# A change to a kernel

A Trainium2 kernel in raw Bass. Each change is traced through the code before it is run; then its result is given, and at the end why.

## The inputs

From the reference program:

~~~python
kernel_name = 'mk_decoder_postln_d1_seqx_r8_f8f59e'
~~~

The reference program's inputs, by name, type and shape:

~~~text
x: float32 [16, 100, 128]
ctx_1024: float32 [16, 1444, 128]
fside_Bx16_0: float32 [16, 16]
L0_attn_g_norm: float32 [128]
L0_attn_w_qkv: float32 [128, 384]
L0_attn_b_qkv: float32 [384]
L0_attn_w_proj: float32 [128, 128]
L0_attn_b_proj: float32 [128]
L0_xattn_ln1_w: float32 [128]
L0_xattn_ln1_b: float32 [128]
L0_xattn_ln2_w: float32 [128]
L0_xattn_ln2_b: float32 [128]
L0_xattn_Wq: float32 [128, 1024]
L0_xattn_Wkv: float32 [128, 2048]
L0_xattn_Wout: float32 [1024, 128]
L0_ffn_w_q: float32 [128, 2048]
L0_ffn_bn_gamma: float32 [2048]
L0_ffn_bn_beta: float32 [2048]
L0_ffn_keys: float32 [8, 32, 2, 128]
L0_ffn_down_embed: float32 [1024, 128]
L0_ffn_up_embed: float32 [1024, 128]
~~~

## The kernel

This version passes the check below. Parts that the changes do not touch are left out, as marked.

~~~python
from contextlib import ExitStack
import concourse.bass as bass
from concourse import mybir
F32 = mybir.dt.float32
F16 = mybir.dt.float16
BF16 = mybir.dt.bfloat16
U32 = mybir.dt.uint32
ALU = mybir.AluOpType
ACT = mybir.ActivationFunctionType
AX_X = mybir.AxisListType.X
P = 128
B, S, D = 16, 100, 128
NT = B * S
G = 4
NG = B // G
T = 1444
TF = T // P
TR = T - TF * P
NTILE = TF + 1
H, DH = 16, 64
HQ = H * S
PW = NTILE * P
NM = (HQ + P - 1) // P
LN3 = 1.0986122886681098
ATT_SCALE = LN3 / float(D) ** 0.5
EPS_RMS, EPS = 1e-6, 1e-5
QA_SCALE = 64.0
HEADROOM = 6.0
FH, KEYS, KD, NE = 8, 32, 128, 1024
NB = 2 * FH
def front(nc, a, m, ps):
    with ExitStack() as ctx:
        def sb(name, shape, dt=F32):
            return ctx.enter_context(nc.sbuf_tensor(name, shape, dt))
        def sem(name):
            return ctx.enter_context(nc.semaphore(name))
# ... lines 37 to 50 left out
        qa = sq_all
        ms = sb("ms", [S, B])
        rr = sb("rr", [S, B])
        xr = sb("xr", [S, B, D])
        x2b = sb("x2b", [S, B, D])
        hT = sb("hT", [D, NT])
        rot_a = sb("rot_a", [D, G, S])
        rot_b = sb("rot_b", [D, G, S])
        qT = sb("qT", [D, NT])
        kT = sb("kT", [D, NT])
        v_sb = sb("v_sb", [S, B, D])
        mx = sb("mx", [S, B])
        nb = sb("nb", [S, B])
        rs = sb("rs", [S, B])
# ... lines 65 to 88 left out
        ident, ident16, nhalf = m["ident"], m["ident16"], m["nhalf"]
# ... lines 90 to 123 left out
        def _(sp):
            sp.dma_start(x_tok[:, :, :], a["x"].rearrange("b s d -> s b d")).then_inc(ld_x, 16)
            sp.dma_start(w_qkv[:, :], a["L0_attn_w_qkv"]).then_inc(ld_att, 16)
            context_load(sp, cx, a, first)
            for n in range(2):
                for half in range(2):
                    src = n * D + (1 - half) * (D // 2)
                    dst = n * D + half * (D // 2)
                    sp.dma_start(w_swap[:, dst:dst + D // 2],
                                 a["L0_attn_w_qkv"][:, src:src + D // 2]).then_inc(ld_att, 16)
                    sp.dma_start(b_swap[half * (D // 2):(half + 1) * (D // 2), n:n + 1],
                                 a["L0_attn_b_qkv"][src:src + D // 2, :]).then_inc(ld_att, 16)
            for n in range(3):
                sp.dma_start(b_qkv[:, n:n + 1], a["L0_attn_b_qkv"][n * D:(n + 1) * D, :]).then_inc(ld_att, 16)
            sp.dma_start(g_col[:, :], a["L0_attn_g_norm"]).then_inc(ld_att, 16)
            sp.dma_start(cos_t[:, :], a["cos_t"]).then_inc(ld_att, 16)
            sp.dma_start(sin_t[:, :], a["sin_t"]).then_inc(ld_att, 16)
            sp.dma_start(w_proj[:, :], a["L0_attn_w_proj"]).then_inc(ld_att, 16)
            sp.dma_start(bp_row[:, :], a["L0_attn_b_proj"].rearrange("d a -> a d").to_broadcast([S, D])).then_inc(ld_att, 16)
            sp.dma_start(w2_col[:, :], a["L0_xattn_ln2_w"]).then_inc(ld_att, 16)
            sp.dma_start(b2_col[:, :], a["L0_xattn_ln2_b"]).then_inc(ld_att, 16)
            ld = [(wk_t, a["wk_t"].rearrange("(h c) d -> c h d", c=DH)),
                  (wq_t, a["wq_t"].rearrange("(h c) d -> c h d", c=DH)),
                  (wv_t, a["wv_t"].rearrange("(h c) d -> c h d", c=DH)),
                  (wout, a["L0_xattn_Wout"].rearrange("(h c) n -> c h n", c=DH))]
            sp.dma_start(w1_row[:, :], a["L0_xattn_ln1_w"].rearrange("d a -> a d").to_broadcast([DH, D])).then_inc(ld_fold, 16)
            sp.dma_start(b1_row[:, :], a["L0_xattn_ln1_b"].rearrange("d a -> a d").to_broadcast([DH, D])).then_inc(ld_fold, 16)
            for dst, src in ld:
                sp.dma_start(dst[:, :, :], src).then_inc(ld_fold, 16)
            sp.dma_start(side[:, :, :].rearrange("p b h -> p (b h)"),
                         a["fside_Bx16_0"].rearrange("b h -> (b h)").rearrange("(a n) -> a n", a=1).to_broadcast([D, B * H])).then_inc(ld_side, 16)
            context_load(sp, cx, a, first.next())
        LD_ATT, LD_FOLD = 16 * 19, 16 * 6
# ... lines 157 to 421 left out
    def __init__(self, i, off):
        self.i, self.off = i, off
# ... lines 424 to 455 left out
    src = a["ctx_1024"][bass.ds(bt.index(), 1), :, :].rearrange("a t d -> (a t) d")
# ... lines 457 to 494 left out
        ins = dve.tensor_scalar(c.xh[0:r, n, 1:D], c.raw[bt.par][0:r, n, 1:D], c.cmv[bt.par][0:r, n, 0:1],
                                c.crs[bt.par][0:r, n:n + 1], ALU.subtract, ALU.mult)
# ... lines 497 to 511 left out
LAG = 4
RING = 6
E_BUF, P_BUF, N_BUF = 2, 3, 4
LAST = HQ - (NM - 1) * P
GT = 4
GROUPS = -(-NM // GT)
ALL_TILES = B * NM
POOL_LO = (0, 3, 4, 7)
Q_SLOTS, FIRST_Q_SLOTS = (1, 6, 9, 10), (5, 6, 9, 10)
Y_SLOTS = (8, 12, NM, NM + 3, NM + 4, NM + 5)
Y_HEADS = tuple(tuple(range(h, min(h + 3, H))) for h in range(0, H, 3))
DRAIN = LAG + 3
STAT_SLOTS = (1, 4, 5, 7)
NORM_SLOTS = (9, 10, 11)
# ... lines 526 to 547 left out
JOBS = [j for t in range(-1, ALL_TILES + DRAIN) for j in jobs_of(t)]
# ... lines 549 to 554 left out
def group_number(t):
    return t // NM * GROUPS + t % NM // GT
def cross(nc, a, m, ps):
    with ExitStack() as ctx:
        def sb(name, shape, dt=F32):
            return ctx.enter_context(nc.sbuf_tensor(name, shape, dt))
        def sem(name):
            return ctx.enter_context(nc.semaphore(name))
        nhalf = m["nhalf"]
        w2h, sc1, kb, x1, x2 = m["w2h"], m["sc1"], m["kb"], m["x1"], m["x2"]
# ... lines 565 to 579 left out
        cx = m["context"]
        xa_hi, xa_lo, xh_done, xa_hi_done, xa_lo_done, pv_done, dve_waited = (
            cx.xa_hi, cx.xa_lo, cx.xh_done, cx.xa_hi_done, cx.xa_lo_done, cx.pv_done, cx.dve_waited)
        pad_done, cur_done = sem("pad_done"), sem("cur_done")
        q_hi_done, q_lo_done = sem("q_hi_done"), sem("q_lo_done")
        job_rdy, q_taken, y_taken = sem("job_rdy"), sem("q_taken"), sem("y_taken")
        s_rdy, max_done, bias_done = sem("s_rdy"), sem("max_done"), sem("bias_done")
# ... lines 587 to 589 left out
        u_done, y_chain, y_norm, y_rstd = (sem(n) for n in ("u_done", "y_chain", "y_norm", "y_rstd"))
# ... lines 591 to 599 left out
        def _(sp):
# ... lines 601 to 624 left out
            for t in range(ALL_TILES):
# ... lines 626 to 628 left out
                if i == 0 and b + 3 < B:
                    sp.wait_ge(xh_done, b + 2)
                    context_load(sp, cx, a, Batch(None, b + 3))
                if i == 5 and b + 1 < B:
                    turn_context(b + 1, 0, xa_hi_done)
                if i == 6 and b + 1 < B:
                    turn_context(b + 1, 1, xa_lo_done)
        @block.gpsimd
        def _(pool):
# ... lines 638 to 642 left out
            def queries_lo(b, g):
                cols = slice(g * 4 * S, (g + 1) * 4 * S)
                pool.wait_ge(q_hi_done, 4 * b + g + 1)
                if b >= 2:
                    pool.wait_ge(s_rdy, NM * (b - 1))
                pool.tensor_tensor(out=q_lo[b % 2][:, cols], in0=q32[:, cols], in1=q_hi[b % 2][:, cols],
                                   op=ALU.subtract).then_inc(q_lo_done, 1)
            def low_half(t):
# ... lines 651 to 654 left out
                pool.tensor_tensor(out=p[t % P_BUF][rows, 1, 0:T], in0=e32[t % E_BUF][rows, :], in1=p[t % P_BUF][rows, 0, 0:T],
                                   op=ALU.subtract).then_inc(lo_pool, 1)
            def y_rstd_pow(b):
                pool.wait_ge(y_norm, 4 * b + 3)
                pool.tensor_tensor(out=yrs[:, :], in0=yve[:, :], in1=nhalf[0:S, 0:1], op=ALU.pow).then_inc(y_rstd, 1)
            current(0)
            for k in range(P_BUF):
                pool.memset(p[k][:, :, T:PW], 0.0).then_inc(pad_done, 1)
            queries_lo(0, 0)
            context_rstd(pool, cx, nhalf, Batch(None, 1))
            for t in range(ALL_TILES + DRAIN):
# ... lines 666 to 673 left out
                        queries_lo(of, g)
                    elif g == len(Y_SLOTS) - 1:
                        y_rstd_pow(of)
                if i == 8 and b + 2 < B:
                    context_rstd(pool, cx, nhalf, Batch(None, b + 2))
                if i in NORM_SLOTS and b + 2 < B:
                    context_norm(pool, cx, Batch(None, b + 2), NORM_SLOTS.index(i))
# ... lines 681 to 860 left out
STEP_TOK = 2 * P
NSTEP = -(-NT // STEP_TOK)
PAD = P + 4
def step_shape(i):
    left = NT - i * STEP_TOK
    return (2, P) if left >= STEP_TOK else (-(-left // P), min(left, P))
def ffn(nc, a, m, ps, out):
    with ExitStack() as ctx, ExitStack() as early:
        def sb(name, shape, dt=F32, until=ctx):
            return until.enter_context(nc.sbuf_tensor(name, shape, dt))
        def sem(name):
            return ctx.enter_context(nc.semaphore(name))
        ident, nhalf, x2 = m["ident"], m["nhalf"], m["x2"]
        NC = NE // P
        K8 = 8
        HK = FH * K8
        QP = 32
        f_down, f_up = sb("f_down", [D, NE]), sb("f_up", [P, NC, D])
        x2T, xcT = sb("x2T", [D, NT]), sb("xcT", [D, NT])
        sim_w, sim_c = sb("sim_w", [D, NB * KEYS]), sb("sim_c", [P, NB * KEYS], BF16)
        ones_b = sb("ones_b", [P, P], BF16)
        off8 = sb("off8", [P, 1])
        iota_w = sb("iota_w", [P, P, P], F16)
        iota_c, iota_j = sb("iota_c", [P, 2 * NC, P], F16), sb("iota_j", [P, K8, K8], F16)
        simb = sb("simb", [P, 2, NB, KEYS])
        top, idx, idxf = sb("top", [P, 2, NB, K8]), sb("idx", [P, 2, NB, K8], U32), sb("idxf", [P, 2, NB, K8], F16)
# ... lines 887 to 900 left out
        wgt = sb("wgt", [P, NC, 2 * P])
        ost = sb("ost", [P, 2, D])
        fst, fmv, fve, frs, fnm = sb("fst", [P, 2, 6]), sb("fmv", [P, 2, 2]), sb("fve", [P, 2]), sb("frs", [P, 2]), sb("fnm", [P, 2])
        f_wq, f_wqt = sb("f_wq", [D, NB * KD], until=early), sb("f_wqt", [KD, NB, D], until=early)
        f_keys = sb("f_keys", [KD, NB, KEYS], until=early)
        f_gam, f_bet = sb("f_gam", [KD, NB], until=early), sb("f_bet", [KD, NB], until=early)
        xct = sb("xct", [S, B, D], until=early)
        msum, mean = sb("msum", [D, NG], until=early), sb("mean", [D, 1], until=early)
        cov, cw = sb("cov", [D, D], until=early), sb("cw", [KD, NB, D], until=early)
        var, vrs, gain = (sb(n, [KD, NB], until=early) for n in ("var", "vrs", "gain"))
        kscaled = sb("kscaled", [KD, NB, KEYS], until=early)
        c_rest, c_part = sb("c_rest", [1, 2, NB * KEYS], until=early), sb("c_part", [1, 2, NB * KEYS], BF16, until=early)
        iota_i, iota_f = sb("iota_i", [P, P], mybir.dt.int32, until=early), sb("iota_f", [P, P], until=early)
        early.close()
        oneh = sb("oneh", [P, P, PAD], F16)
        f_ld, f_waited = sem("f_ld"), sem("f_waited")
        fc_done, x2T_ps, x2T_done, mean_done, xcT_done = (sem(n) for n in ("fc_done", "x2T_ps", "x2T_done", "mean_done", "xcT_done"))
        xct_ps, xct_done, cov_ps, cov_done = (sem(n) for n in ("xct_ps", "xct_done", "cov_ps", "cov_done"))
        cw_ps, cw_done, var_done, vrs_done, gain_done = (sem(n) for n in ("cw_ps", "cw_done", "var_done", "vrs_done", "gain_done"))
        simc_ps, simc_hi, simc_rest, simc_done = (sem(n) for n in ("simc_ps", "simc_hi", "simc_rest", "simc_done"))
        simw_ps, simw_done, wide_done = sem("simw_ps"), sem("simw_done"), sem("wide_done")
        sim_ps, sim_done, top_done, comb_done, best_done = (sem(n) for n in ("sim_ps", "sim_done", "top_done", "comb_done", "best_done"))
        dsc_done, esc_done, pick, sel_done, selT_ps, selT_done = (sem(n) for n in ("dsc_done", "esc_done", "pick", "sel_done", "selT_ps", "selT_done"))
        wlo_done, oneh_done, g_ps, g_done, y_ps, z_done, z_rstd, fnm_done, o_done, out_done = (
            sem("f" + n) for n in ("wlo_done", "oneh_done", "g_ps", "g_done", "y_ps", "z_done", "z_rstd", "nm_done", "o_done", "out_done"))
        h_ps, gel_done = sem("h_ps"), sem("gel_done")
        wide_idx, soft_done = sem("wide_idx"), sem("soft_done")
        block = ctx.enter_context(nc.Block())
        def cols(i):
            nh, w = step_shape(i)
            return slice(i * STEP_TOK, i * STEP_TOK + nh * w)
        def groups(i):
            return step_shape(i)[1] // QP
# ... lines 934 to 936 left out
            return v.rearrange("p (a s) -> p a s", a=nh)
        @block.sync
        def _(sp):
            for dst, src in ((f_wq[:, :], a["L0_ffn_w_q"]),
                             (f_wqt[:, 0:FH, :], a["ffn_wq_t"][0:FH * KD, :].rearrange("(n e) d -> e n d", e=KD)),
                             (f_wqt[:, FH:NB, :], a["ffn_wq_t"][FH * KD:NB * KD, :].rearrange("(n e) d -> e n d", e=KD)),
                             (f_keys[:, :, :], a["ffn_keys_t"].rearrange("e s h k -> e (s h) k")),
                             (f_gam[:, :], a["L0_ffn_bn_gamma"]),
                             (f_bet[:, :], a["L0_ffn_bn_beta"]),
                             (f_down[:, :], a["ffn_down_t"]),
                             (f_up[:, :, :], a["L0_ffn_up_embed"].rearrange("(c e) d -> e c d", e=P))):
                sp.dma_start(dst, src).then_inc(f_ld, 16)
            flat = out.rearrange("b s d -> (b s) d")
            for i in range(NSTEP):
                nh, w = step_shape(i)
                sp.wait_ge(o_done, i + 1)
                sp.dma_start(flat[cols(i), :].rearrange("(a s) d -> s a d", a=nh), ost[0:w, 0:nh, :]).then_inc(out_done, 16)
            sp.wait_ge(out_done, 16 * NSTEP)
        @block.gpsimd
        def _(pool):
            pool.iota(iota_i[:, :], pattern=[[1, P]], base=0, channel_multiplier=0).then_inc(fc_done, 1)
            pool.memset(ones_b[:, :], 1.0).then_inc(fc_done, 1)
            pool.memset(sim_c[:, :], 0.0).then_inc(fc_done, 1)
            pool.memset(off8[:, :], 0.0).then_inc(fc_done, 1)
            pool.wait_ge(fc_done, 4)
            pool.memset(off8[HK:P, :], float(NC)).then_inc(fc_done, 1)
            pool.wait_ge(fc_done, 5)
            pool.tensor_copy(iota_f[:, :], iota_i[:, :]).then_inc(fc_done, 1)
            pool.wait_ge(var_done, 3)
            pool.tensor_tensor(out=vrs[:, :], in0=var[:, :], in1=nhalf[:, 0:NB], op=ALU.pow).then_inc(vrs_done, 1)
            def combine(i):
                nh, w = step_shape(i)
                pool.wait_ge(top_done, 2 * i + 1)
                if i:
                    pool.wait_ge(best_done, 2 * i)
# ... lines 972 to 986 left out
            norm_rstd(NSTEP - 1)
        @block.scalar
        def _(act):
            for k in range(NG):
                act.wait_ge(x2T_ps, k + 1)
                act.activation(x2T[:, k * G * S:(k + 1) * G * S], ps[:, k, 0:G * S], ACT.Copy,
                               accum_out=msum[:, k:k + 1]).then_inc(x2T_done, 1)
            act.wait_ge(fc_done, 6)
            act.wait_ge(simc_ps, 1)
            act.activation(sim_c[0:1, :], ps[0:1, 6, :], ACT.Copy).then_inc(simc_hi, 1)
            for k in range(NG):
                act.wait_ge(xct_ps, k + 1)
                act.activation(xct[:, k * G:(k + 1) * G, :], ps[0:S, 4 + k % 2, :].rearrange("s (b d) -> s b d", b=G), ACT.Copy).then_inc(xct_done, 1)
            act.wait_ge(cov_ps, 1)
            act.activation(cov[:, :], ps[:, 0, 0:D], ACT.Copy, scale=1.0 / NT).then_inc(cov_done, 1)
            act.activation(iota_w[:, :, :], iota_f[:, :].rearrange("p (e a) -> p e a", a=1).to_broadcast([P, P, P]), ACT.Copy)
            act.activation(iota_c[:, :, :], iota_f[:, 0:2 * NC].rearrange("p (e a) -> p e a", a=1).to_broadcast([P, 2 * NC, P]), ACT.Copy)
            act.activation(iota_j[:, :, :], iota_f[:, 0:K8].rearrange("p (j a) -> p j a", a=1).to_broadcast([P, K8, K8]),
                           ACT.Copy).then_inc(wide_done, 1)
            act.wait_ge(simc_rest, 4)
            act.activation(sim_c[32:33, :], c_part[0:1, 0, :], ACT.Copy)
            act.activation(sim_c[64:65, :], c_part[0:1, 1, :], ACT.Copy).then_inc(simc_done, 1)
            act.wait_ge(simw_ps, 1)
            act.activation(sim_w[:, :], ps[:, 5, :], ACT.Copy).then_inc(simw_done, 1)
            def sims_out(i):
                nh, w = step_shape(i)
                act.wait_ge(sim_ps, i + 1)
                if i:
                    act.wait_ge(top_done, 2 * i)
                act.activation(simb[0:w, 0:nh, :, :].rearrange("s a n k -> s a (n k)"), ps[0:w, 0:nh, :], ACT.Copy).then_inc(sim_done, 1)
            def hidden(i, r):
                nh, w = step_shape(i)
                act.wait_ge(h_ps, 2 * i + r + 1)
                if r == 0 and i >= 2:
                    act.wait_ge(g_done, group_number(i - 1, 0))
                act.activation(gel[i % 2][:, 4 * r:4 * r + 4, 0:nh * w].rearrange("e (b c) s -> e b c s", b=2),
                               ps[:, 2:4, :].rearrange("e b (c s) -> e b c s", c=2)[:, :, :, 0:nh * w],
                               ACT.Gelu_apprx_tanh).then_inc(gel_done, 1)
# ... lines 1025 to 1036 left out
                    ins = act.activation(ost[0:w, hf, :], ps[0:w, 7, hf * D:(hf + 1) * D], ACT.Identity,
                                         bias=fnm[0:w, hf:hf + 1], scale=frs[0:w, hf:hf + 1])
                ins.then_inc(o_done, 1)
            sims_out(0)
            for i in range(NSTEP):
                nh, w = step_shape(i)
                j = nh * HK
# ... lines 1044 to 1059 left out
            last_norm(NSTEP - 1)
        @block.vector
        def _(dve):
            dve.wait_ge(x2T_done, NG)
            dve.tensor_reduce(mean[:, :], msum[:, :], AX_X, ALU.add).then_inc(mean_done, 1)
            dve.wait_ge(mean_done, 1)
            dve.tensor_scalar(mean[:, :], mean[:, :], 1.0 / NT, None, ALU.mult).then_inc(mean_done, 1)
            dve.wait_ge(mean_done, 2)
            for k in range(NG):
                ks = slice(k * G * S, (k + 1) * G * S)
                dve.tensor_scalar(xcT[:, ks], x2T[:, ks], mean[:, 0:1], None, ALU.subtract).then_inc(xcT_done, 1)
            dve.wait_ge(simc_hi, 1)
            dve.tensor_tensor(out=c_rest[:, 0, :], in0=ps[0:1, 6, :], in1=sim_c[0:1, :], op=ALU.subtract).then_inc(simc_rest, 1)
            dve.wait_ge(simc_rest, 1)
            dve.tensor_copy(c_part[:, 0, :], c_rest[:, 0, :]).then_inc(simc_rest, 1)
            dve.wait_ge(simc_rest, 2)
            dve.tensor_tensor(out=c_rest[:, 1, :], in0=c_rest[:, 0, :], in1=c_part[:, 0, :], op=ALU.subtract).then_inc(simc_rest, 1)
            dve.wait_ge(simc_rest, 3)
            dve.tensor_copy(c_part[:, 1, :], c_rest[:, 1, :]).then_inc(simc_rest, 1)
            for k in range(4):
                ns = slice(4 * k, 4 * k + 4)
                dve.wait_ge(cw_ps, k + 1)
                dve.tensor_tensor(out=cw[:, ns, :], in0=ps[:, 1 + k, :].rearrange("e (n d) -> e n d", n=4),
                                  in1=f_wqt[:, ns, :], op=ALU.mult).then_inc(cw_done, 1)
                dve.wait_ge(cw_done, k + 1)
                ins = dve.tensor_reduce(var[:, ns], cw[:, ns, :], AX_X, ALU.add)
            ins.then_inc(var_done, 1)
            dve.wait_ge(var_done, 1)
            dve.tensor_scalar(var[:, :], var[:, :], 0.0, None, ALU.max).then_inc(var_done, 1)
            dve.wait_ge(var_done, 2)
            dve.tensor_scalar(var[:, :], var[:, :], EPS, None, ALU.add).then_inc(var_done, 1)
            dve.wait_ge(vrs_done, 1)
            dve.tensor_tensor(out=gain[:, :], in0=vrs[:, :], in1=f_gam[:, :], op=ALU.mult).then_inc(gain_done, 1)
            dve.wait_ge(gain_done, 1)
            dve.tensor_tensor(out=kscaled[:, :, :], in0=f_keys[:, :, :],
                              in1=gain[:, :].rearrange("e (n a) -> e n a", a=1).to_broadcast([KD, NB, KEYS]), op=ALU.mult).then_inc(gain_done, 1)
            dve.wait_ge(wide_done, 1)
            def weigh(i, n):
                nh, w = step_shape(i)
                g = group_number(i, n)
# ... lines 1100 to 1124 left out
            def norm_shift(i):
                nh, w = step_shape(i)
                dve.wait_ge(z_rstd, i + 1)
                if i:
                    dve.wait_ge(o_done, i)
                dve.scalar_tensor_tensor(out=fnm[0:w, 0:nh], in0=fmv[0:w, 0:nh, 0], scalar=-1.0, in1=frs[0:w, 0:nh],
                                         op0=ALU.mult, op1=ALU.mult).then_inc(fnm_done, 1)
            def step(i):
                nh, w = step_shape(i)
                j, na, nb = nh * HK, nh * NB, nh * NC
                dve.wait_ge(sim_done, i + 1)
                if i:
                    dve.wait_ge(comb_done, i)
                    dve.wait_ge(pick, 7 * i)
                dve.sem_inc(f_waited, 1)
                for hf in range(nh):
                    for n in range(NB):
                        ins = dve.max(top[0:w, hf, n, :], simb[0:w, hf, n, :])
                    if hf == nh - 1:
                        ins.then_inc(top_done, 1)
                    if i >= 2:
                        norm_stats(i - 2, hf)
# ... lines 1147 to 1150 left out
                for hf in range(nh):
                    for n in range(NB):
                        ins = dve.max_index(idx[0:w, hf, n, :], top[0:w, hf, n, :], simb[0:w, hf, n, :])
                    if hf == 0 and i >= 2:
                        norm_stats(i - 2, 2)
                ins.then_inc(top_done, 1)
                if i >= 2:
                    norm_shift(i - 2)
                dve.wait_ge(top_done, 2 * i + 2)
                dve.tensor_copy(idxf[0:w, 0:nh, :, :], idx[0:w, 0:nh, :, :]).then_inc(pick, 1)
                if i:
                    weigh(i - 1, 0)
# ... lines 1163 to 1248 left out
            norm_shift(NSTEP - 1)
        @block.tensor
        def _(pe):
            for k in range(NG):
                for j in range(G):
                    last = pe.transpose(ps[:, k, j * S:(j + 1) * S], x2[:, k * G + j, :], ident[0:S, 0:S])
                last.then_inc(x2T_ps, 1)
            pe.wait_ge(f_ld, 16 * 8)
            for n in range(NB):
                last = pe.matmul(ps[0:1, 6, n * KEYS:(n + 1) * KEYS], f_bet[:, n:n + 1], f_keys[:, n, :], start=True, stop=True)
            last.then_inc(simc_ps, 1)
            for k in range(NG):
                pe.wait_ge(xcT_done, k + 1)
                if k >= 2:
                    pe.wait_ge(xct_done, k - 1)
                for j in range(G):
                    b = k * G + j
                    last = pe.transpose(ps[0:S, 4 + k % 2, j * D:(j + 1) * D], xcT[:, b * S:(b + 1) * S], ident[:, :])
                last.then_inc(xct_ps, 1)
            for b in range(B):
                if b % G == 0:
                    pe.wait_ge(xct_done, b // G + 1)
                last = pe.matmul(ps[:, 0, 0:D], xct[:, b, :], xct[:, b, :], start=b == 0, stop=b == B - 1)
            last.then_inc(cov_ps, 1)
            pe.wait_ge(cov_done, 1)
            for n in range(NB):
                last = pe.matmul(ps[:, 1 + n // 4, (n % 4) * D:(n % 4 + 1) * D], f_wq[:, n * KD:(n + 1) * KD], cov[:, :], start=True, stop=True)
                if n % 4 == 3:
                    last.then_inc(cw_ps, 1)
            pe.wait_ge(gain_done, 2)
            for n in range(NB):
                last = pe.matmul(ps[:, 5, n * KEYS:(n + 1) * KEYS], f_wqt[:, n, :], kscaled[:, n, :], start=True, stop=True)
            last.then_inc(simw_ps, 1)
            pe.wait_ge(simc_done, 1)
            pe.wait_ge(simw_done, 1)
            def sims(i):
                nh, w = step_shape(i)
                if i:
                    pe.wait_ge(sim_done, i)
                for hf in range(nh):
                    at = slice(i * STEP_TOK + hf * w, i * STEP_TOK + (hf + 1) * w)
                    pe.matmul(ps[0:w, hf, :], ones_b[:, 0:w], sim_c[:, :], start=True, stop=False)
                    last = pe.matmul(ps[0:w, hf, :], xcT[:, at], sim_w[:, :], start=False, stop=True)
                last.then_inc(sim_ps, 1)
            def hidden(i, r):
                nh, w = step_shape(i)
                if i or r:
                    pe.wait_ge(gel_done, 2 * i + r)
                for c in range(4):
                    last = pe.matmul(ps[:, 2 + c // 2, (c % 2) * STEP_TOK:(c % 2) * STEP_TOK + nh * w],
                                     f_down[:, (4 * r + c) * P:(4 * r + c + 1) * P], x2T[:, cols(i)], start=True, stop=True)
                last.then_inc(h_ps, 1)
# ... lines 1301 to 1331 left out
                    for c in range(NC):
                        last = pe.matmul(ps[0:w, 7, hf * D:(hf + 1) * D], wgt[:, c, hf * w:(hf + 1) * w], f_up[:, c, :], start=False, stop=c == NC - 1)
                last.then_inc(y_ps, 1)
            sims(0)
            for i in range(NSTEP):
                hidden(i, 0)
                if i:
# ... lines 1339 to 1352 left out
def decoder(nc, a, out):
    with ExitStack() as whole, ExitStack() as part:
        def sb(name, shape, dt=F32, until=whole):
            return until.enter_context(nc.sbuf_tensor(name, shape, dt))
        ps = whole.enter_context(nc.psum_tensor("ps", [P, 8, 512], F32))
        m = {
            "ident": sb("ident", [P, P]), "nhalf": sb("nhalf", [P, B]),
            "x2": sb("x2", [S, B, D]),
            "ident16": sb("ident16", [P, P], F16, part),
            "qa_hi": sb("qa_hi", [D, H, D], F16, part), "qa_lo": sb("qa_lo", [D, H, D], F16, part),
            "ln_hi": sb("ln_hi", [D, NT], F16, part), "ln_lo": sb("ln_lo", [D, NT], F16, part),
# ... lines 1364 to 1368 left out
        m["context"] = Context(lambda name, shape, dt=F32: sb(name, shape, dt, part), lambda name: whole.enter_context(nc.semaphore(name)))
# ... lines 1370 to 1373 left out
def kernel(**inputs):
# ... lines 1375 to 1396 left out
    for n, v in arrays.items():
        v = np.ascontiguousarray(v)
        feed[f"in_{n}"] = v
        aps[n] = nc.dram_tensor(f"in_{n}", v.shape, mybir.dt.from_np(v.dtype), kind="ExternalInput").ap()
    out = nc.dram_tensor("out_x", (B, S, D), F32, kind="ExternalOutput").ap()
# ... lines 1402 to 1405 left out
~~~

## The check

Each version is built for the chip and then run in the instruction-level simulator with its race detector on. The run must end, and the outputs must be finite and agree with the reference within bounds. A version can fail by a data race, a semaphore race, a deadlock, NaN or inf, wrong values, a read of memory that it has not written, or a refusal by the build. The simulator fills memory that was never written with NaN and refuses most reads of bytes that still belong to an earlier tile.

## Change 1, to the kernel above

~~~diff
--- before.py
+++ after.py
@@ -51,14 +51,12 @@
         qa = sq_all
         ms = sb("ms", [S, B])
         rr = sb("rr", [S, B])
-        xr = sb("xr", [S, B, D])
-        x2b = sb("x2b", [S, B, D])
+        xr, x2b, v_sb = m["weights"].as_tokens()
         hT = sb("hT", [D, NT])
         rot_a = sb("rot_a", [D, G, S])
         rot_b = sb("rot_b", [D, G, S])
         qT = sb("qT", [D, NT])
         kT = sb("kT", [D, NT])
-        v_sb = sb("v_sb", [S, B, D])
         mx = sb("mx", [S, B])
         nb = sb("nb", [S, B])
         rs = sb("rs", [S, B])
@@ -580,7 +578,7 @@
         cx = m["context"]
         xa_hi, xa_lo, xh_done, xa_hi_done, xa_lo_done, pv_done, dve_waited = (
             cx.xa_hi, cx.xa_lo, cx.xh_done, cx.xa_hi_done, cx.xa_lo_done, cx.pv_done, cx.dve_waited)
-        pad_done, cur_done = sem("pad_done"), sem("cur_done")
+        pad_done, cur_done, x2sum_done = sem("pad_done"), sem("cur_done"), sem("x2sum_done")
         q_hi_done, q_lo_done = sem("q_hi_done"), sem("q_lo_done")
         job_rdy, q_taken, y_taken = sem("job_rdy"), sem("q_taken"), sem("y_taken")
         s_rdy, max_done, bias_done = sem("s_rdy"), sem("max_done"), sem("bias_done")
@@ -629,6 +627,8 @@
                 if i == 0 and b + 3 < B:
                     sp.wait_ge(xh_done, b + 2)
                     context_load(sp, cx, a, Batch(None, b + 3))
+                if (b, i) in WEIGHT_SLOTS:
+                    load_weights(sp, m["weights"], a, WEIGHT_SLOTS[b, i])
                 if i == 5 and b + 1 < B:
                     turn_context(b + 1, 0, xa_hi_done)
                 if i == 6 and b + 1 < B:
@@ -658,6 +658,7 @@
                 pool.wait_ge(y_norm, 4 * b + 3)
                 pool.tensor_tensor(out=yrs[:, :], in0=yve[:, :], in1=nhalf[0:S, 0:1], op=ALU.pow).then_inc(y_rstd, 1)
             current(0)
+            pool.memset(m["x2sum"][:, :], 0.0).then_inc(x2sum_done, 1)
             for k in range(P_BUF):
                 pool.memset(p[k][:, :, T:PW], 0.0).then_inc(pad_done, 1)
             queries_lo(0, 0)
@@ -674,6 +675,10 @@
                         queries_lo(of, g)
                     elif g == len(Y_SLOTS) - 1:
                         y_rstd_pow(of)
+                if i == 7 and 0 < b < B:
+                    pool.wait_ge(y_norm, 4 * b)
+                    pool.wait_ge(x2sum_done, b)
+                    pool.tensor_tensor(out=m["x2sum"][:, :], in0=m["x2sum"][:, :], in1=x2[:, b - 1, :], op=ALU.add).then_inc(x2sum_done, 1)
                 if i == 8 and b + 2 < B:
                     context_rstd(pool, cx, nhalf, Batch(None, b + 2))
                 if i in NORM_SLOTS and b + 2 < B:
@@ -864,18 +869,51 @@
 def step_shape(i):
     left = NT - i * STEP_TOK
     return (2, P) if left >= STEP_TOK else (-(-left // P), min(left, P))
+class FfnWeights:
+    def __init__(self, sb, sem):
+        self.wq, self.wqt = sb("f_wq", [D, NB * KD]), sb("f_wqt", [KD, NB, D])
+        self.keys = sb("f_keys", [KD, NB, KEYS])
+        self.gam, self.bet = sb("f_gam", [KD, NB]), sb("f_bet", [KD, NB])
+        experts = sb("f_experts", [P, 2, NE])
+        self.down, self.up = experts[:, 0, :], experts[:, 1, :].rearrange("e (c d) -> e c d", d=D)
+        self.setup_ld, self.expert_ld = sem("setup_ld"), sem("expert_ld")
+        self.buffers = (self.wqt[0:S, :, :], self.wq[0:S, :].rearrange("s (b d) -> s b d", d=D),
+                        experts[0:S, :, :].rearrange("s a (b d) -> s (a b) d", d=D))
+    def as_tokens(self):
+        return self.buffers
+SETUP_LOADS, EXPERT_LOADS = 11, 4
+WEIGHT_SLOTS = {(b, i): 4 * n + k for n, b in enumerate(range(B - 3, B)) for k, i in enumerate((1, 4, 7, 10))}
+def load_weights(sp, f, a, k):
+    if k < 4:
+        e = slice(k * 4 * KD, (k + 1) * 4 * KD)
+        sp.dma_start(f.wq[:, e], a["L0_ffn_w_q"][:, e]).then_inc(f.setup_ld, 16)
+    elif k < 8:
+        n = slice(4 * (k - 4), 4 * (k - 3))
+        sp.dma_start(f.wqt[:, n, :], a["ffn_wq_t"][n.start * KD:n.stop * KD, :].rearrange("(n e) d -> e n d", e=KD)).then_inc(f.setup_ld, 16)
+    elif k == 8:
+        sp.dma_start(f.keys[:, :, :], a["ffn_keys_t"].rearrange("e s h k -> e (s h) k")).then_inc(f.setup_ld, 16)
+        sp.dma_start(f.gam[:, :], a["L0_ffn_bn_gamma"]).then_inc(f.setup_ld, 16)
+        sp.dma_start(f.bet[:, :], a["L0_ffn_bn_beta"]).then_inc(f.setup_ld, 16)
+    elif k == 9:
+        for e in range(0, NE, NE // 2):
+            sp.dma_start(f.down[:, e:e + NE // 2], a["ffn_down_t"][:, e:e + NE // 2]).then_inc(f.expert_ld, 16)
+    elif k == 10:
+        up = a["L0_ffn_up_embed"].rearrange("(c e) d -> e c d", e=P)
+        for c in range(0, NE // P, 4):
+            sp.dma_start(f.up[:, c:c + 4, :], up[:, c:c + 4, :]).then_inc(f.expert_ld, 16)
 def ffn(nc, a, m, ps, out):
     with ExitStack() as ctx, ExitStack() as early:
         def sb(name, shape, dt=F32, until=ctx):
             return until.enter_context(nc.sbuf_tensor(name, shape, dt))
         def sem(name):
             return ctx.enter_context(nc.semaphore(name))
-        ident, nhalf, x2 = m["ident"], m["nhalf"], m["x2"]
+        ident, x2, x2sum, f = m["ident"], m["x2"], m["x2sum"], m["weights"]
+        nhalf = m["nhalf"]
+        f_wq, f_wqt, f_keys, f_gam, f_bet, f_down, f_up = f.wq, f.wqt, f.keys, f.gam, f.bet, f.down, f.up
         NC = NE // P
         K8 = 8
         HK = FH * K8
         QP = 32
-        f_down, f_up = sb("f_down", [D, NE]), sb("f_up", [P, NC, D])
         x2T, xcT = sb("x2T", [D, NT]), sb("xcT", [D, NT])
         sim_w, sim_c = sb("sim_w", [D, NB * KEYS]), sb("sim_c", [P, NB * KEYS], BF16)
         ones_b = sb("ones_b", [P, P], BF16)
@@ -901,24 +939,26 @@
         wgt = sb("wgt", [P, NC, 2 * P])
         ost = sb("ost", [P, 2, D])
         fst, fmv, fve, frs, fnm = sb("fst", [P, 2, 6]), sb("fmv", [P, 2, 2]), sb("fve", [P, 2]), sb("frs", [P, 2]), sb("fnm", [P, 2])
-        f_wq, f_wqt = sb("f_wq", [D, NB * KD], until=early), sb("f_wqt", [KD, NB, D], until=early)
-        f_keys = sb("f_keys", [KD, NB, KEYS], until=early)
-        f_gam, f_bet = sb("f_gam", [KD, NB], until=early), sb("f_bet", [KD, NB], until=early)
-        xct = sb("xct", [S, B, D], until=early)
-        msum, mean = sb("msum", [D, NG], until=early), sb("mean", [D, 1], until=early)
-        cov, cw = sb("cov", [D, D], until=early), sb("cw", [KD, NB, D], until=early)
+        total = sb("total", [S, D], until=early)
+        ones_s = sb("ones_s", [S, S], until=early)
+        xc = sb("xc", [S, B, D], until=early)
+        mean = sb("mean", [D, 1], until=early)
+        ones_d = sb("ones_d", [D, 1], until=early)
+        cov, cw = sb("cov", [D, D], until=early), sb("cw", [D, NB * KD], until=early)
         var, vrs, gain = (sb(n, [KD, NB], until=early) for n in ("var", "vrs", "gain"))
         kscaled = sb("kscaled", [KD, NB, KEYS], until=early)
         c_rest, c_part = sb("c_rest", [1, 2, NB * KEYS], until=early), sb("c_part", [1, 2, NB * KEYS], BF16, until=early)
         iota_i, iota_f = sb("iota_i", [P, P], mybir.dt.int32, until=early), sb("iota_f", [P, P], until=early)
         early.close()
         oneh = sb("oneh", [P, P, PAD], F16)
-        f_ld, f_waited = sem("f_ld"), sem("f_waited")
-        fc_done, x2T_ps, x2T_done, mean_done, xcT_done = (sem(n) for n in ("fc_done", "x2T_ps", "x2T_done", "mean_done", "xcT_done"))
-        xct_ps, xct_done, cov_ps, cov_done = (sem(n) for n in ("xct_ps", "xct_done", "cov_ps", "cov_done"))
-        cw_ps, cw_done, var_done, vrs_done, gain_done = (sem(n) for n in ("cw_ps", "cw_done", "var_done", "vrs_done", "gain_done"))
+        f_waited, fc_done, ones_done, x2T_ps, x2T_done, xcT_done = (
+            sem(n) for n in ("f_waited", "fc_done", "ones_done", "x2T_ps", "x2T_done", "xcT_done"))
+        total_done, mean_ps, mean_done, xc_done, cov_ps, cov_done = (
+            sem(n) for n in ("total_done", "mean_ps", "mean_done", "xc_done", "cov_ps", "cov_done"))
+        cw_ps, cw_done, var_ps, var_done, vrs_done, gain_done = (sem(n) for n in ("cw_ps", "cw_done", "var_ps", "var_done", "vrs_done", "gain_done"))
         simc_ps, simc_hi, simc_rest, simc_done = (sem(n) for n in ("simc_ps", "simc_hi", "simc_rest", "simc_done"))
-        simw_ps, simw_done, wide_done = sem("simw_ps"), sem("simw_done"), sem("wide_done")
+        simw_ps, simw_done, wide_done, narrow_done = sem("simw_ps"), sem("simw_done"), sem("wide_done"), sem("narrow_done")
+        first_ps, first_done = sem("first_ps"), sem("first_done")
         sim_ps, sim_done, top_done, comb_done, best_done = (sem(n) for n in ("sim_ps", "sim_done", "top_done", "comb_done", "best_done"))
         dsc_done, esc_done, pick, sel_done, selT_ps, selT_done = (sem(n) for n in ("dsc_done", "esc_done", "pick", "sel_done", "selT_ps", "selT_done"))
         wlo_done, oneh_done, g_ps, g_done, y_ps, z_done, z_rstd, fnm_done, o_done, out_done = (
@@ -926,6 +966,11 @@
         h_ps, gel_done = sem("h_ps"), sem("gel_done")
         wide_idx, soft_done = sem("wide_idx"), sem("soft_done")
         block = ctx.enter_context(nc.Block())
+        HALF_SIM = NB * KEYS // 2
+        def sim_half(p):
+            return slice(p * HALF_SIM, (p + 1) * HALF_SIM)
+        def group(k):
+            return slice(k * G * S, (k + 1) * G * S)
         def cols(i):
             nh, w = step_shape(i)
             return slice(i * STEP_TOK, i * STEP_TOK + nh * w)
@@ -937,15 +982,6 @@
             return v.rearrange("p (a s) -> p a s", a=nh)
         @block.sync
         def _(sp):
-            for dst, src in ((f_wq[:, :], a["L0_ffn_w_q"]),
-                             (f_wqt[:, 0:FH, :], a["ffn_wq_t"][0:FH * KD, :].rearrange("(n e) d -> e n d", e=KD)),
-                             (f_wqt[:, FH:NB, :], a["ffn_wq_t"][FH * KD:NB * KD, :].rearrange("(n e) d -> e n d", e=KD)),
-                             (f_keys[:, :, :], a["ffn_keys_t"].rearrange("e s h k -> e (s h) k")),
-                             (f_gam[:, :], a["L0_ffn_bn_gamma"]),
-                             (f_bet[:, :], a["L0_ffn_bn_beta"]),
-                             (f_down[:, :], a["ffn_down_t"]),
-                             (f_up[:, :, :], a["L0_ffn_up_embed"].rearrange("(c e) d -> e c d", e=P))):
-                sp.dma_start(dst, src).then_inc(f_ld, 16)
             flat = out.rearrange("b s d -> (b s) d")
             for i in range(NSTEP):
                 nh, w = step_shape(i)
@@ -954,6 +990,8 @@
             sp.wait_ge(out_done, 16 * NSTEP)
         @block.gpsimd
         def _(pool):
+            pool.memset(ones_s[:, :], 1.0).then_inc(ones_done, 1)
+            pool.memset(ones_d[:, :], 1.0).then_inc(ones_done, 1)
             pool.iota(iota_i[:, :], pattern=[[1, P]], base=0, channel_multiplier=0).then_inc(fc_done, 1)
             pool.memset(ones_b[:, :], 1.0).then_inc(fc_done, 1)
             pool.memset(sim_c[:, :], 0.0).then_inc(fc_done, 1)
@@ -962,7 +1000,10 @@
             pool.memset(off8[HK:P, :], float(NC)).then_inc(fc_done, 1)
             pool.wait_ge(fc_done, 5)
             pool.tensor_copy(iota_f[:, :], iota_i[:, :]).then_inc(fc_done, 1)
-            pool.wait_ge(var_done, 3)
+            pool.wait_ge(fc_done, 6)
+            pool.tensor_copy(iota_c[:, :, :], iota_f[:, 0:2 * NC].rearrange("p (e a) -> p e a", a=1).to_broadcast([P, 2 * NC, P]))
+            pool.tensor_copy(iota_j[:, :, :], iota_f[:, 0:K8].rearrange("p (j a) -> p j a", a=1).to_broadcast([P, K8, K8])).then_inc(narrow_done, 1)
+            pool.wait_ge(var_done, 1)
             pool.tensor_tensor(out=vrs[:, :], in0=var[:, :], in1=nhalf[:, 0:NB], op=ALU.pow).then_inc(vrs_done, 1)
             def combine(i):
                 nh, w = step_shape(i)
@@ -987,32 +1028,33 @@
             norm_rstd(NSTEP - 1)
         @block.scalar
         def _(act):
-            for k in range(NG):
+            def turned_out(k):
                 act.wait_ge(x2T_ps, k + 1)
-                act.activation(x2T[:, k * G * S:(k + 1) * G * S], ps[:, k, 0:G * S], ACT.Copy,
-                               accum_out=msum[:, k:k + 1]).then_inc(x2T_done, 1)
+                act.activation(x2T[:, group(k)], ps[:, 7, 0:G * S], ACT.Copy).then_inc(x2T_done, 1)
             act.wait_ge(fc_done, 6)
             act.wait_ge(simc_ps, 1)
             act.activation(sim_c[0:1, :], ps[0:1, 6, :], ACT.Copy).then_inc(simc_hi, 1)
-            for k in range(NG):
-                act.wait_ge(xct_ps, k + 1)
-                act.activation(xct[:, k * G:(k + 1) * G, :], ps[0:S, 4 + k % 2, :].rearrange("s (b d) -> s b d", b=G), ACT.Copy).then_inc(xct_done, 1)
+            turned_out(0)
             act.wait_ge(cov_ps, 1)
             act.activation(cov[:, :], ps[:, 0, 0:D], ACT.Copy, scale=1.0 / NT).then_inc(cov_done, 1)
-            act.activation(iota_w[:, :, :], iota_f[:, :].rearrange("p (e a) -> p e a", a=1).to_broadcast([P, P, P]), ACT.Copy)
-            act.activation(iota_c[:, :, :], iota_f[:, 0:2 * NC].rearrange("p (e a) -> p e a", a=1).to_broadcast([P, 2 * NC, P]), ACT.Copy)
-            act.activation(iota_j[:, :, :], iota_f[:, 0:K8].rearrange("p (j a) -> p j a", a=1).to_broadcast([P, K8, K8]),
-                           ACT.Copy).then_inc(wide_done, 1)
             act.wait_ge(simc_rest, 4)
             act.activation(sim_c[32:33, :], c_part[0:1, 0, :], ACT.Copy)
             act.activation(sim_c[64:65, :], c_part[0:1, 1, :], ACT.Copy).then_inc(simc_done, 1)
-            act.wait_ge(simw_ps, 1)
-            act.activation(sim_w[:, :], ps[:, 5, :], ACT.Copy).then_inc(simw_done, 1)
+            for p in range(2):
+                act.wait_ge(simw_ps, p + 1)
+                act.activation(sim_w[:, sim_half(p)], ps[:, 4 + p, 0:HALF_SIM], ACT.Copy).then_inc(simw_done, 1)
+            for p in range(2):
+                act.wait_ge(first_ps, p + 1)
+                ins = act.activation(simb[:, :, p * FH:(p + 1) * FH, :].rearrange("s a n k -> s a (n k)"),
+                                     ps[:, 0:2, sim_half(p)], ACT.Copy)
+                ins.then_inc(first_done, 1)
+            for k in range(1, NG):
+                turned_out(k)
+            act.activation(iota_w[:, :, :], iota_f[:, :].rearrange("p (e a) -> p e a", a=1).to_broadcast([P, P, P]), ACT.Copy).then_inc(wide_done, 1)
             def sims_out(i):
                 nh, w = step_shape(i)
-                act.wait_ge(sim_ps, i + 1)
-                if i:
-                    act.wait_ge(top_done, 2 * i)
+                act.wait_ge(sim_ps, i)
+                act.wait_ge(top_done, 2 * i)
                 act.activation(simb[0:w, 0:nh, :, :].rearrange("s a n k -> s a (n k)"), ps[0:w, 0:nh, :], ACT.Copy).then_inc(sim_done, 1)
             def hidden(i, r):
                 nh, w = step_shape(i)
@@ -1037,7 +1079,6 @@
                     ins = act.activation(ost[0:w, hf, :], ps[0:w, 7, hf * D:(hf + 1) * D], ACT.Identity,
                                          bias=fnm[0:w, hf:hf + 1], scale=frs[0:w, hf:hf + 1])
                 ins.then_inc(o_done, 1)
-            sims_out(0)
             for i in range(NSTEP):
                 nh, w = step_shape(i)
                 j = nh * HK
@@ -1060,14 +1101,18 @@
             last_norm(NSTEP - 1)
         @block.vector
         def _(dve):
-            dve.wait_ge(x2T_done, NG)
-            dve.tensor_reduce(mean[:, :], msum[:, :], AX_X, ALU.add).then_inc(mean_done, 1)
+            dve.tensor_tensor(out=total[:, :], in0=x2sum[:, :], in1=x2[:, B - 1, :], op=ALU.add).then_inc(total_done, 1)
+            dve.wait_ge(mean_ps, 1)
+            for k in range(NG):
+                ks = slice(k * G, (k + 1) * G)
+                dve.scalar_tensor_tensor(out=xc[:, ks, :], in0=ps[0:S, 3, 0:D].rearrange("s (a d) -> s a d", a=1).to_broadcast([S, G, D]),
+                                         scalar=-1.0 / NT, in1=x2[:, ks, :], op0=ALU.mult, op1=ALU.add).then_inc(xc_done, 1)
+            dve.tensor_scalar(mean[:, :], ps[:, 3, D:D + 1], 1.0 / NT, None, ALU.mult).then_inc(mean_done, 1)
             dve.wait_ge(mean_done, 1)
-            dve.tensor_scalar(mean[:, :], mean[:, :], 1.0 / NT, None, ALU.mult).then_inc(mean_done, 1)
-            dve.wait_ge(mean_done, 2)
-            for k in range(NG):
-                ks = slice(k * G * S, (k + 1) * G * S)
-                dve.tensor_scalar(xcT[:, ks], x2T[:, ks], mean[:, 0:1], None, ALU.subtract).then_inc(xcT_done, 1)
+            def centred(k):
+                dve.wait_ge(x2T_done, k + 1)
+                dve.tensor_scalar(xcT[:, group(k)], x2T[:, group(k)], mean[:, 0:1], None, ALU.subtract).then_inc(xcT_done, 1)
+            centred(0)
             dve.wait_ge(simc_hi, 1)
             dve.tensor_tensor(out=c_rest[:, 0, :], in0=ps[0:1, 6, :], in1=sim_c[0:1, :], op=ALU.subtract).then_inc(simc_rest, 1)
             dve.wait_ge(simc_rest, 1)
@@ -1077,23 +1122,16 @@
             dve.wait_ge(simc_rest, 3)
             dve.tensor_copy(c_part[:, 1, :], c_rest[:, 1, :]).then_inc(simc_rest, 1)
             for k in range(4):
-                ns = slice(4 * k, 4 * k + 4)
+                es = slice(k * 4 * KD, (k + 1) * 4 * KD)
                 dve.wait_ge(cw_ps, k + 1)
-                dve.tensor_tensor(out=cw[:, ns, :], in0=ps[:, 1 + k, :].rearrange("e (n d) -> e n d", n=4),
-                                  in1=f_wqt[:, ns, :], op=ALU.mult).then_inc(cw_done, 1)
-                dve.wait_ge(cw_done, k + 1)
-                ins = dve.tensor_reduce(var[:, ns], cw[:, ns, :], AX_X, ALU.add)
-            ins.then_inc(var_done, 1)
-            dve.wait_ge(var_done, 1)
-            dve.tensor_scalar(var[:, :], var[:, :], 0.0, None, ALU.max).then_inc(var_done, 1)
-            dve.wait_ge(var_done, 2)
-            dve.tensor_scalar(var[:, :], var[:, :], EPS, None, ALU.add).then_inc(var_done, 1)
+                dve.tensor_tensor(out=cw[:, es], in0=ps[:, k % 3, :], in1=f_wq[:, es], op=ALU.mult).then_inc(cw_done, 1)
+            dve.wait_ge(var_ps, 1)
+            dve.tensor_scalar(var[:, :], ps[:, 6, 0:NB], 0.0, EPS, ALU.max, ALU.add).then_inc(var_done, 1)
             dve.wait_ge(vrs_done, 1)
             dve.tensor_tensor(out=gain[:, :], in0=vrs[:, :], in1=f_gam[:, :], op=ALU.mult).then_inc(gain_done, 1)
             dve.wait_ge(gain_done, 1)
             dve.tensor_tensor(out=kscaled[:, :, :], in0=f_keys[:, :, :],
                               in1=gain[:, :].rearrange("e (n a) -> e n a", a=1).to_broadcast([KD, NB, KEYS]), op=ALU.mult).then_inc(gain_done, 1)
-            dve.wait_ge(wide_done, 1)
             def weigh(i, n):
                 nh, w = step_shape(i)
                 g = group_number(i, n)
@@ -1132,15 +1170,24 @@
             def step(i):
                 nh, w = step_shape(i)
                 j, na, nb = nh * HK, nh * NB, nh * NC
-                dve.wait_ge(sim_done, i + 1)
-                if i:
+                if i:
+                    dve.wait_ge(sim_done, i)
                     dve.wait_ge(comb_done, i)
                     dve.wait_ge(pick, 7 * i)
-                dve.sem_inc(f_waited, 1)
+                    dve.sem_inc(f_waited, 1)
+                else:
+                    for part in range(2):
+                        dve.wait_ge(first_done, part + 1)
+                        dve.sem_inc(f_waited, 1)
+                        for hf in range(nh):
+                            for n in range(part * FH, (part + 1) * FH):
+                                ins = dve.max(top[0:w, hf, n, :], simb[0:w, hf, n, :])
+                    ins.then_inc(top_done, 1)
                 for hf in range(nh):
-                    for n in range(NB):
-                        ins = dve.max(top[0:w, hf, n, :], simb[0:w, hf, n, :])
-                    if hf == nh - 1:
+                    if i:
+                        for n in range(NB):
+                            ins = dve.max(top[0:w, hf, n, :], simb[0:w, hf, n, :])
+                    if i and hf == nh - 1:
                         ins.then_inc(top_done, 1)
                     if i >= 2:
                         norm_stats(i - 2, hf)
@@ -1156,6 +1203,11 @@
                 ins.then_inc(top_done, 1)
                 if i >= 2:
                     norm_shift(i - 2)
+                if i == 0:
+                    for k in range(1, NG):
+                        centred(k)
+                    dve.wait_ge(narrow_done, 1)
+                    dve.wait_ge(wide_done, 1)
                 dve.wait_ge(top_done, 2 * i + 2)
                 dve.tensor_copy(idxf[0:w, 0:nh, :, :], idx[0:w, 0:nh, :, :]).then_inc(pick, 1)
                 if i:
@@ -1249,42 +1301,60 @@
             norm_shift(NSTEP - 1)
         @block.tensor
         def _(pe):
-            for k in range(NG):
+            def turn(k):
+                if k:
+                    pe.wait_ge(x2T_done, k)
                 for j in range(G):
-                    last = pe.transpose(ps[:, k, j * S:(j + 1) * S], x2[:, k * G + j, :], ident[0:S, 0:S])
+                    last = pe.transpose(ps[:, 7, j * S:(j + 1) * S], x2[:, k * G + j, :], ident[0:S, 0:S])
                 last.then_inc(x2T_ps, 1)
-            pe.wait_ge(f_ld, 16 * 8)
+            pe.wait_ge(f.setup_ld, 16 * SETUP_LOADS)
             for n in range(NB):
                 last = pe.matmul(ps[0:1, 6, n * KEYS:(n + 1) * KEYS], f_bet[:, n:n + 1], f_keys[:, n, :], start=True, stop=True)
             last.then_inc(simc_ps, 1)
-            for k in range(NG):
-                pe.wait_ge(xcT_done, k + 1)
-                if k >= 2:
-                    pe.wait_ge(xct_done, k - 1)
-                for j in range(G):
-                    b = k * G + j
-                    last = pe.transpose(ps[0:S, 4 + k % 2, j * D:(j + 1) * D], xcT[:, b * S:(b + 1) * S], ident[:, :])
-                last.then_inc(xct_ps, 1)
+            pe.wait_ge(ones_done, 2)
+            pe.wait_ge(total_done, 1)
+            pe.matmul(ps[0:S, 3, 0:D], ones_s[:, :], total[:, :], start=True, stop=True)
+            pe.matmul(ps[:, 3, D:D + 1], total[:, :], ones_s[:, 0:1], start=True, stop=True).then_inc(mean_ps, 1)
+            turn(0)
             for b in range(B):
                 if b % G == 0:
-                    pe.wait_ge(xct_done, b // G + 1)
-                last = pe.matmul(ps[:, 0, 0:D], xct[:, b, :], xct[:, b, :], start=b == 0, stop=b == B - 1)
+                    pe.wait_ge(xc_done, b // G + 1)
+                last = pe.matmul(ps[:, 0, 0:D], xc[:, b, :], xc[:, b, :], start=b == 0, stop=b == B - 1)
             last.then_inc(cov_ps, 1)
             pe.wait_ge(cov_done, 1)
+            for k in range(4):
+                if k == 3:
+                    pe.wait_ge(cw_done, 1)
+                pe.matmul(ps[:, k % 3, :], cov[:, :], f_wq[:, k * 4 * KD:(k + 1) * 4 * KD], start=True, stop=True).then_inc(cw_ps, 1)
+            pe.wait_ge(simc_rest, 4)
             for n in range(NB):
-                last = pe.matmul(ps[:, 1 + n // 4, (n % 4) * D:(n % 4 + 1) * D], f_wq[:, n * KD:(n + 1) * KD], cov[:, :], start=True, stop=True)
-                if n % 4 == 3:
-                    last.then_inc(cw_ps, 1)
+                if n % 4 == 0:
+                    pe.wait_ge(cw_done, n // 4 + 1)
+                last = pe.matmul(ps[:, 6, n:n + 1], cw[:, n * KD:(n + 1) * KD], ones_d[:, :], start=True, stop=True)
+            last.then_inc(var_ps, 1)
             pe.wait_ge(gain_done, 2)
-            for n in range(NB):
-                last = pe.matmul(ps[:, 5, n * KEYS:(n + 1) * KEYS], f_wqt[:, n, :], kscaled[:, n, :], start=True, stop=True)
-            last.then_inc(simw_ps, 1)
+            for p in range(2):
+                for n in range(p * FH, (p + 1) * FH):
+                    last = pe.matmul(ps[:, 4 + p, (n - p * FH) * KEYS:(n - p * FH + 1) * KEYS], f_wqt[:, n, :], kscaled[:, n, :], start=True, stop=True)
+                last.then_inc(simw_ps, 1)
             pe.wait_ge(simc_done, 1)
-            pe.wait_ge(simw_done, 1)
+            pe.wait_ge(xcT_done, 1)
+            for p in range(2):
+                pe.wait_ge(simw_done, p + 1)
+                for hf in range(2):
+                    pe.matmul(ps[:, hf, sim_half(p)], ones_b[:, :], sim_c[:, sim_half(p)], start=True, stop=False)
+                    last = pe.matmul(ps[:, hf, sim_half(p)], xcT[:, hf * P:(hf + 1) * P], sim_w[:, sim_half(p)], start=False, stop=True)
+                last.then_inc(first_ps, 1)
+            for k in range(1, NG):
+                turn(k)
+            pe.wait_ge(f.expert_ld, 16 * EXPERT_LOADS)
             def sims(i):
                 nh, w = step_shape(i)
-                if i:
-                    pe.wait_ge(sim_done, i)
+                if i == 1:
+                    pe.wait_ge(xcT_done, NG)
+                    pe.wait_ge(first_done, 2)
+                else:
+                    pe.wait_ge(sim_done, i - 1)
                 for hf in range(nh):
                     at = slice(i * STEP_TOK + hf * w, i * STEP_TOK + (hf + 1) * w)
                     pe.matmul(ps[0:w, hf, :], ones_b[:, 0:w], sim_c[:, :], start=True, stop=False)
@@ -1332,7 +1402,6 @@
                     for c in range(NC):
                         last = pe.matmul(ps[0:w, 7, hf * D:(hf + 1) * D], wgt[:, c, hf * w:(hf + 1) * w], f_up[:, c, :], start=False, stop=c == NC - 1)
                 last.then_inc(y_ps, 1)
-            sims(0)
             for i in range(NSTEP):
                 hidden(i, 0)
                 if i:
@@ -1357,7 +1426,8 @@
         ps = whole.enter_context(nc.psum_tensor("ps", [P, 8, 512], F32))
         m = {
             "ident": sb("ident", [P, P]), "nhalf": sb("nhalf", [P, B]),
-            "x2": sb("x2", [S, B, D]),
+            "x2": sb("x2", [S, B, D]), "x2sum": sb("x2sum", [S, D]),
+            "weights": FfnWeights(sb, lambda name: whole.enter_context(nc.semaphore(name))),
             "ident16": sb("ident16", [P, P], F16, part),
             "qa_hi": sb("qa_hi", [D, H, D], F16, part), "qa_lo": sb("qa_lo", [D, H, D], F16, part),
             "ln_hi": sb("ln_hi", [D, NT], F16, part), "ln_lo": sb("ln_lo", [D, NT], F16, part),
~~~

### Trace

1. Hunks in order.
- front: `xr, x2b, v_sb` become views of `m["weights"]`.
- cross: new semaphore `x2sum_done`; SP weight loads at `WEIGHT_SLOTS`; Pool zeroes `x2sum` and accumulates into it at i == 7.
- module: `FfnWeights`, `load_weights`, 11 setup loads and 4 expert loads.
- ffn buffers: weights leave `early`; `total`, `ones_s`, `xc`, `ones_d` arrive; `cw` becomes [D, 2048].
- ffn SP and Pool: weight loads go; ones memsets and the `iota_c`/`iota_j` copies (`narrow_done`) arrive.
- ffn ACT: x2 turned through bank 7, `sim_w` in halves from banks 4 and 5, first sims in halves from banks 0 and 1.
- ffn DVE: mean and `xc` from bank 3, one-op `var`, split first `max`, late `centred`.
- ffn PE: means in bank 3, cov in bank 0, cw in banks 0-2, var in bank 6, halves of `sim_w` and of the first sims.
- decoder: `x2sum` and `weights` live throughout.

2. Views. `wqt[0:S]` is [100,16,128]. `wq[0:S]` has 2048 = 16*128 columns. `experts[0:S]` has 2*1024 columns and gives (a b) = 16 rows of 128. All match [S,B,D]. The three tokens lie in three distinct tensors, and all are front locals. Cross prints `x1, x2` from `m`, so the weights overwrite only front's temporaries, in a later block.

3. Load counts. `WEIGHT_SLOTS` gives b=13 k=0..3, b=14 k=4..7, b=15 k=8..11. The `setup_ld` total is 4 + 4 + 3 = 11; `expert_ld` is 2 + 2 = 4; k=11 does nothing. PE waits for 176 and for 64, the full totals, so the Trainium skill's DMA warning about intermediate counts does not bite. DVE reads `f_wq`, `f_gam` and `f_keys` only after `cw_ps` or later, behind PE's 176.

4. `x2sum`. Memset raises `x2sum_done` to 1. At b=1 Pool waits 1 and raises it to 2; at b=15 it waits 15 and raises it to 16. Batches 0..14 are added, and DVE adds batch 15 in `total`. Could Pool's wait `y_norm >= 4*b` at slot 7 block its own `y_rstd_pow(b-1)`? The last Y slot is NM+5 = 18, with NM=13, which is i=5 of the next batch, and `DRAIN` = 7 ends at i=6. Slot 7 comes after both. The fourth `y_norm` increment is in left-out lines.

5. Space and aliasing. New `early` holds 512 + 400 + 8192 + 4 + 4 + 512 + 8192 + 192 + 2048 + 4096 + 2048 + 1024 = 27224 bytes. `oneh` is 128*132*2 = 33792, laid over it. Could a first `oneh` write hit a live reader? DVE waits `narrow_done` and `wide_done` before the later picks, which closes the `iota_f` reads on Pool and ACT. PE's reads of `xc`, `total`, `cw` and `kscaled` precede `first_ps`, and DVE has waited `first_done` 2. The full totals of cross and ffn cannot be formed from printed lines.

6. Mean and covariance. `pe.matmul(ps[0:S, 3, 0:D], ones_s, total)` gives the column sum on every token row; the second matmul gives [D,1] in column 128 of bank 3. DVE waits `mean_ps` after both. `xc` = x2 - sum/1600, with one PSUM and one SBUF input, which is legal for VectorE. Cov runs b=0..15 over `xc` in bank 0, waiting `xc_done` 1, 2, 3, 4. ACT reads it after `cov_ps`.

7. cw and var. k=0,1,2 use banks 0,1,2; k=3 returns to bank 0 after `cw_done` 1. Bank 0's earlier cov read ended by `cov_done`. `cov` is symmetric, so cw[d, e] times wq[d, e] summed over d by `ones_d` gives var[e, n]. Bank 6 is rewritten after `simc_rest` 4, beyond DVE's read (increment 1) and ACT's (`simc_hi`). `var` then gets max 0 and add EPS in one instruction, and Pool waits `var_done` 1.

8. `sim_w` halves. PE writes bank 4, then bank 5; ACT copies bank 4 after `simw_ps` 1 while PE fills bank 5. The banks differ, so no clash arises here.

9. First sims, p=0. PE waits `simw_done` 1 and writes `ps[:, 0, 0:256]` and `ps[:, 1, 0:256]`, two fp32-output groups, then `first_ps` 1. ACT then runs `act.activation(simb[:, :, 0:8, :], ps[:, 0:2, 0:256])`.

10. First sims, p=1. What does PE wait for? Only `pe.wait_ge(simw_done, p + 1)`, that is 2. ACT issues its second `sim_w` copy before it waits `first_ps` 1, so `simw_done` 2 says nothing of the first `simb` read. PE then writes `ps[:, 0, 256:512]` and `ps[:, 1, 256:512]`, the same banks 0 and 1 over all four quadrants, while ACT may be reading columns 0:256 of them. The columns are disjoint, but the Trainium skill's PSUM page says that a TensorE write and a ScalarE read in one bank × quadrant collide even at disjoint columns, and that guarding goes by bank. `first_done` 1 would order them, yet PE looks at `first_done` only in `sims(1)`, with 2. The overlap is also likely in time: on `first_ps` 1, ACT starts its read and PE, usually already past `simw_done` 2, starts the next matmul.

11. Could `start=True` of the second half harm values? It clears bits, not data, and the first half's group is stopped, so values stand. The defect is the unordered bank access alone.

12. Later counters. `sims(1)` waits `xcT_done` 4 and `first_done` 2; `sims(2)` waits `sim_done` 1; `sims_out(1)` waits `sim_ps` 1 and `top_done` 2. Step 0 raises `top_done` once after its split max and once after `max_index`, reaching 2. `step(1)` waits `sim_done` 1. The shift by one is consistent.

13. Bank 7 turns. `turn(k)` waits `x2T_done` k; ACT's `turned_out(1..3)` follows the first `simb` copies, which need only `first_ps`. `centred(1..3)` waits `x2T_done` 2..4. No cycle appears. `hidden(0)` writes banks 2 and 3: bank 2's reader ended by `cw_done` 3, and bank 3's mean read ended before `xcT_done` 1, which PE waited. It reads x2T columns 0..255, inside group 0 (0..399).

14. Weighing. Buffers, counts and algebra hold on the printed lines. The open place is step 10: PE's second half of the first sims against ACT's copy of the first half, both in banks 0 and 1, with no semaphore between them. The forecast is a data race of the PSUM bank kind; the remaining doubt is whether the detector judges by bank or by bytes.

Verdict before the run: it fails with a data race (chance of passing: 30 in 100).

### Result

The version failed with a data race.

~~~text
PsumBankConflict: PSUM bank conflict (core 0): Activation READ(ps) and the earlier PE WRITE(ps) both use PSUM bank 0, partitions 0-31, and nothing orders them: the earlier instruction is PE instruction #10640 and engine Activation is only synchronized with PE instructions through #10638.
Prior Instruction I-20516 :  PE Matmult out=[dt.float32@ps_set+256:[[4096, 128], [1, 256]]] in=[dt.float32@sim_w_set+256:[[512, 128], [1, 256]], dt.float32@xcT_set:[[1600, 128], [1, 128]]] start_tensor_calc=False stop_tensor_calc=True tile_size=(128, 128) tile_position=(0, 0) 
Current Instruction I-19080 : ACT Activation wait:S[first_ps]>=1 out=[dt.float32@simb_set:[[1024, 128], [512, 2], [1, 256]]] in=[dt.float32@ps_set:[[4096, 128], [512, 2], [1, 256]], 0, 1, 0] func=ActivationFunctionType.Copy  update:S[first_done]++1
~~~

## Trying a fix

Step 10 found this fault. I-20516 is PE's second-half write at `ps_set+256` in bank 0; I-19080 is ACT's first-half read, waiting only `first_ps` 1. Activation is synchronized through #10638, not #10640. PE must wait `first_done` 1 before its second half.

~~~diff
--- before.py
+++ after.py
@@ -1342,4 +1342,6 @@
             for p in range(2):
                 pe.wait_ge(simw_done, p + 1)
+                if p:
+                    pe.wait_ge(first_done, p)
                 for hf in range(2):
                     pe.matmul(ps[:, hf, sim_half(p)], ones_b[:, :], sim_c[:, sim_half(p)], start=True, stop=False)
~~~

`first_done` 1 comes when ACT has read columns 0:256 of banks 0 and 1, so PE's second half can no longer meet that read. ACT needs only `first_ps` 1 to get there, so no cycle forms, and the split `max` stays. No count or buffer changes. The remaining risk is a second fault later in ffn: bank use and any `f_waited` consumer in left-out lines, since step 0's split `max` now raises `f_waited` twice. Chance of passing: 85 in 100.

The patched version passed the check.

The pass confirms that `first_done` 1 orders PE's second-half writes after ACT's first read in the simulator; the patched version was not run on a chip. The patch cures the fault. It gives up the overlap of that ACT copy with PE's second half and keeps the split `max`. Banks 2 and 3 for the second half, with ACT's second copy reading there, would be another place to mend. The forecast's doubt about `f_waited` consumers was a guess at left-out lines.

## Why change 1 failed

The deciding rule is in the Trainium skill's PSUM page: guard by bank and quadrant, since disjoint columns of one bank do not help. Before the change, `sims(0)` had one increment of `sim_ps` after all its writes, so ACT's one copy of those sums out of banks 0 and 1 came after them.

On a chip the overlap would harm: the page measures `PSUM_COLLISION`, status 1004 and mostly wrong reads. This kernel was not run there.

The trace in hindsight. The forecast was right, and step 10 decided it. The doubt in step 14, whether the detector judges by bank or by bytes, is settled: by bank and quadrant. Recounts agree: 11 and 4 loads, 27224 and 33792 bytes, slot 18 becoming i=5, `top_done` 2 after step 0. Step 4's fourth `y_norm` increment and step 5's place of the first `oneh` write rest on left-out lines; the full totals of cross and ffn were not formed. The patched version keeps those parts, so its pass supports them in the simulator only.

To carry over. When one PSUM result is split into halves so that a reader can start early, check that the second half's writes go to other banks or other quadrants, or wait for the first half's read; disjoint columns of one bank give no protection. If the halves move to new banks, check the next writer of those banks too.
